# A change to a kernel

A Trainium2 kernel in Tile for eight cores. Each change is traced through the code before it is run; then its result is given, and at the end why.

## The inputs

From the reference program:

~~~python
kernel_name = 'mk_decoder_postln_d1_seqx_r8_f8d048'
~~~

The reference program's inputs, by name, type and shape, before any split over the cores:

~~~text
x: bfloat16 [32, 56, 128]
ctx_1024: bfloat16 [32, 1500, 128]
L0_attn_Wq: bfloat16 [128, 128]
L0_attn_Wk: bfloat16 [128, 128]
L0_attn_Wv: bfloat16 [128, 128]
L0_attn_Wo: bfloat16 [128, 128]
L0_attn_Ww1: bfloat16 [128, 8]
L0_attn_Ww2: bfloat16 [8, 128]
L0_attn_Wb: bfloat16 [128, 16]
L0_attn_Wf: bfloat16 [128, 16]
L0_attn_delta: bfloat16 [16]
L0_xattn_Wq: bfloat16 [128, 128]
L0_xattn_bq: bfloat16 [128]
L0_xattn_Wk: bfloat16 [128, 128]
L0_xattn_bk: bfloat16 [128]
L0_xattn_Wv: bfloat16 [128, 128]
L0_xattn_bv: bfloat16 [128]
L0_ffn_ln1_g: bfloat16 [128]
L0_ffn_ln1_b: bfloat16 [128]
L0_ffn_w_qkv: bfloat16 [128, 384]
L0_ffn_b_qkv: bfloat16 [384]
L0_ffn_w_o: bfloat16 [128, 128]
L0_ffn_b_o: bfloat16 [128]
L0_ffn_ln2_g: bfloat16 [128]
L0_ffn_ln2_b: bfloat16 [128]
L0_ffn_gate_w: bfloat16 [128, 8]
L0_ffn_gate_b: bfloat16 [8]
L0_ffn_W1: bfloat16 [8, 128, 512]
L0_ffn_b1: bfloat16 [8, 512]
L0_ffn_W2: bfloat16 [8, 512, 128]
L0_ffn_b2: bfloat16 [8, 128]
~~~

## The kernel

This version passes the check below.

~~~python
import contextlib
import numpy as np
import ml_dtypes
from concourse import mybir
BF = mybir.dt.bfloat16
F32 = mybir.dt.float32
AF = mybir.ActivationFunctionType
ALU = mybir.AluOpType
AX = mybir.AxisListType
NB = 4
S = 56
D = 128
H = 16
HD = 8
NK = 1500
KC = 12
E = 8
DFF = 512
BIG = -30000.0
SCALE_HD = HD ** -0.5
EPS = 1e-5
def input_shard_spec():
    c8 = ("core_a", "core_b", "hbm")
    return {"x": (c8, None, None), "ctx_1024": (c8, None, None)}
def _consts():
    p = np.arange(128)
    c = np.arange(64)
    nat = 8 * (c % 8) + c // 8
    perm = np.zeros((128, 128))
    sel112 = np.zeros((128, 128))
    for e in range(2):
        for cc in range(64):
            if nat[cc] < S:
                perm[e * S + nat[cc], e * 64 + cc] = 1.0
        for s in range(S):
            sel112[e * S + s, e * 64 + s] = 1.0
    head = p // HD
    bd = (head[:, None] == head[None, :]).astype(float)
    hm = (head[:, None] == np.arange(H)[None, :]).astype(float)
    t = nat[p % 64]
    valid = nat < S
    first = {
        "perm": perm,
        "ident": np.eye(128),
        "bd": bd,
        "hm": hm,
        "vinit": (p[:, None] % HD == np.arange(HD)[None, :]).astype(float),
        "ntri": -(t[:, None] <= nat[None, :]).astype(float),
    }
    second = {
        "causal": np.where((nat[None, :] > t[:, None]) | ~valid[None, :], BIG, 0.0),
        "onesblk": ((p[:, None] // 64) == (p[None, :] // 64)).astype(float),
        "sel112": sel112,
        "hm48": np.repeat(hm, 48, axis=1),
    }
    for e in range(HD):
        second["sel%d" % e] = bd * (p[None, :] % HD == e)
    for a in range(7):
        second["diag%d" % a] = np.eye(128) * (p % 8 == a)[:, None]
    for pp in range(2):
        for r in range(2):
            m = np.zeros((128, 112))
            for e in range(2):
                for s in range(r, S, 2):
                    m[e * 64 + s, (2 * pp + e) * (S // 2) + s // 2] = 1.0
            second["pr%d%d" % (pp, r)] = m
    out = []
    for blocks in (first, second):
        offs, o = {}, 0
        for k, v in blocks.items():
            offs[k] = (o, v.shape[1])
            o += v.shape[1]
        table = np.concatenate(list(blocks.values()), axis=1).astype(np.float32).astype(ml_dtypes.bfloat16)
        out.append((table, offs))
    return out
def kernel(tc, ins, outs):
    nc = tc.nc
    out = outs[0]
    V, A, G, T = nc.vector, nc.scalar, nc.gpsimd, nc.tensor
    tabs = _consts()
    with contextlib.ExitStack() as st:
        sb = st.enter_context(tc.sbuf_pool(name="sb", bufs=1))
        ps = st.enter_context(tc.psum_pool(name="ps", bufs=7))
        pw_ = st.enter_context(tc.psum_pool(name="pw", bufs=1))
        def bank(shape, dt=F32, name="bk"):
            return ps.tile(shape, dt, name=name, tag="bank")
        def sbt(shape, dt, name):
            return sb.tile(shape, dt, name=name)
        A.preload_act_table_set("natural_log_exp_and_others")
        def load(shape, name, src, eng=nc.sync, dt=BF):
            t = sbt(shape, dt, name)
            eng.dma_start(out=t[:], in_=src)
            return t
        def row(key, n=None, lo=0):
            v = ins[key][:] if n is None else ins[key][lo:lo + n]
            return v.rearrange("(o h) -> o h", o=1)
        def col(key, lo=0, n=128):
            return ins[key][lo:lo + n].rearrange("(d o) -> d o", o=1)
        xn = load([112, 2, D], "xn",
                  ins["x"][:, :, :].rearrange("b s d -> (b s) d").rearrange("(p r) d -> r p d", p=2))
        cdr = [nc.inline_tensor(tabs[k][0], name="ctab%d" % k) for k in range(2)]
        ct = [None, None]
        ct[0] = load(list(tabs[0][0].shape), "cst0", cdr[0][:, :], nc.scalar)
        Ww1 = load([128, 8], "Ww1", ins["L0_attn_Ww1"][:, :])
        Ww2 = load([8, 128], "Ww2", ins["L0_attn_Ww2"][:, :])
        Wb = load([128, 16], "Wb", ins["L0_attn_Wb"][:, :])
        Wk = load([128, 128], "Wk", ins["L0_attn_Wk"][:, :])
        Wq = load([128, 128], "Wq", ins["L0_attn_Wq"][:, :])
        Wf = load([128, 16], "Wf", ins["L0_attn_Wf"][:, :])
        dl = load([1, 16], "dl", row("L0_attn_delta"))
        Wv = load([128, 128], "Wv", ins["L0_attn_Wv"][:, :])
        ct[1] = load(list(tabs[1][0].shape), "cst1", cdr[1][:, :])
        xWq = load([128, 128], "xWq", ins["L0_xattn_Wq"][:, :])
        xWk = load([128, 128], "xWk", ins["L0_xattn_Wk"][:, :])
        xWv = load([128, 128], "xWv", ins["L0_xattn_Wv"][:, :])
        xbq = load([128, 1], "xbq", col("L0_xattn_bq"))
        ctx = []
        for pp in range(2):
            t = load([125, 2, KC, D], "ctx%d" % pp, ins["ctx_1024"][2 * pp:2 * pp + 2].rearrange("b (p c) d -> p b c d", c=KC))
            ctx += [t[:, 0], t[:, 1]]
        Wo = load([128, 128], "Wo", ins["L0_attn_Wo"][:, :])
        bvb = load([128, D], "bvb", row("L0_xattn_bv").broadcast_to([128, D]))
        wqkv = load([128, 384], "wqkv", ins["L0_ffn_w_qkv"][:, :])
        bq4b = sbt([128, 4], BF, "bq4b")
        V.memset(bq4b[:], 0.0)
        for i in range(4):
            nc.sync.dma_start(out=bq4b[32 * i:32 * i + 8, :], in_=ins["L0_ffn_b_qkv"][0:128].rearrange("(g i d) -> i d g", g=4, d=8)[i])
        bvc = load([128, 1], "bvc", col("L0_ffn_b_qkv", 256))
        w_o = load([128, 128], "w_o", ins["L0_ffn_w_o"][:, :])
        b_o = load([1, 128], "b_o", row("L0_ffn_b_o"))
        lnp = sbt([128, 4], BF, "lnp")
        for k, nm_ in enumerate(("ln1_g", "ln1_b", "ln2_g", "ln2_b")):
            nc.sync.dma_start(out=lnp[:, k:k + 1], in_=col("L0_ffn_" + nm_))
        gw = load([128, 8], "gw", ins["L0_ffn_gate_w"][:, :])
        gb = load([112, 8], "gb", row("L0_ffn_gate_b").broadcast_to([112, 8]))
        b1 = load([128, E, 4], "b1", ins["L0_ffn_b1"][:, :].rearrange("e (p c) -> p e c", c=4))
        b2 = load([8, 128], "b2", ins["L0_ffn_b2"][:, :])
        W1 = load([128, E, DFF], "W1", ins["L0_ffn_W1"][:, :, :].rearrange("e d f -> d e f"))
        W2 = load([128, E, 4, D], "W2", ins["L0_ffn_W2"][:, :, :].rearrange("e (p c) d -> p e c d", c=4))
        def C(k):
            for i in range(2):
                if k in tabs[i][1]:
                    o, n = tabs[i][1][k]
                    return ct[i][:, o:o + n]
        ident = C("ident")
        ones = sbt([1, 128], BF, "ones")
        V.memset(ones[:], 1.0)
        onesf = sbt([1, 128], F32, "onesf")
        V.memset(onesf[:], 1.0)
        eps5 = sbt([128, 1], F32, "eps5")
        V.memset(eps5[:], EPS)
        epsq = sbt([128, 1], F32, "epsq")
        V.memset(epsq[:], EPS * EPS)
        eps6 = sbt([128, 1], F32, "eps6")
        V.memset(eps6[:], 1e-6)
        with tc.manual_schedule(engines={mybir.EngineType.Pool, mybir.EngineType.DVE, mybir.EngineType.PE, mybir.EngineType.Activation}):
            prall = [sbt([128, 16, 2, 8, 8], BF, "prall%d" % p) for p in range(2)]
            QS = [sbt([128, 6 * 128 + 8], BF, "QS%d" % p) for p in range(2)]
            QSv = [q[:, 0:768].rearrange("p (k b i a) -> p k b i a", k=6, b=2, i=8) for q in QS]
            Vbd = [sbt([128, 2, 8, 2, 9], BF, "Vbd%d" % p) for p in range(2)]
            P1 = [sbt([128, H, 64], BF, "P1%d" % p) for p in range(2)]
            for p in range(2):
                G.memset(prall[p][:, 9:16], 0.0)
            for p in range(2):
                V.memset(QS[p][:], 0.0)
            WbE = sbt([128, H, HD], BF, "WbE")
            G.tensor_copy(WbE[:], Wb[:].unsqueeze(2).broadcast_to([128, H, HD]))
            for p in range(2):
                G.memset(Vbd[p][:], 0.0)
                for u in range(2):
                    G.memset(Vbd[p][64 * u:64 * u + 64, :, :, u, 8:9], 1.0)
            Stf = [sbt([128, 2560], BF, "St%d" % p) for p in range(2)]
            Stv = [t[:, 0:9 * 256].rearrange("p (u s b a) -> p u s b a", u=9, s=16, b=2) for t in Stf]
            for p in range(2):
                V.tensor_copy(Stv[p][:, 0, 0:8].rearrange("p s b a -> p s (b a)"), C("vinit").unsqueeze(2).broadcast_to([128, 8, 16]))
            for p in range(2):
                G.memset(prall[p][:, 0:9, :, :, 7].rearrange("p s b i -> p (s b) i"), 0.0)
            pw1 = bank([8, 128], F32, "pw1")
            T.matmul(pw1[:], Ww1[:], C("ident"), start=True, stop=True)
            w1T = sbt([8, 128], BF, "w1T")
            A.copy(w1T[:], pw1[:])
            pxT = bank([128, 2, 128], F32, "pxT")
            xT = sbt([128, NB, 64], BF, "xT")
            for pp in range(2):
                T.matmul(pxT[:, pp, :], xn[:, pp, :], C("perm")[0:112], start=True, stop=True)
            V.tensor_copy(xT[:, 0:2].rearrange("p b c -> p (b c)"), pxT[:, 0])
            A.copy(xT[:, 2:4].rearrange("p b c -> p (b c)"), pxT[:, 1])
            xTf = xT[:].rearrange("p b c -> p (b c)")
            pw12 = bank([128, 128], F32, "pw12")
            T.matmul(pw12[:], w1T[:], Ww2[:], start=True, stop=True)
            W12 = sbt([128, 128], BF, "W12")
            A.copy(W12[:], pw12[:])
            pz = bank([128, 288], F32, "pz")
            T.matmul(pz[:, 0:256], WbE[:].rearrange("p h d -> p (h d)"), xTf, start=True, stop=True)
            pw = bank([128, 256], F32, "pw")
            T.matmul(pw[:], W12[:], xTf, start=True, stop=True)
            fl = lambda t: t[:].rearrange("p b i a -> p (b i a)")
            wTa = sbt([128, NB, 8, 8], BF, "wT")
            bwa = sbt([128, NB, 8, 8], BF, "bw")
            qTa = sbt([128, NB, 8, 8], BF, "qT")
            sq = sbt([128, 256], BF, "sq")
            zc = sbt([128, 256], F32, "zc")
            ez = sbt([128, 256], F32, "ez")
            li = sbt([128, 256], F32, "li")
            az = sbt([128, 32], F32, "az")
            V.tensor_scalar(out=zc[:], in0=pz[:, 0:256], scalar1=-30.0, scalar2=None, op0=ALU.max)
            A.activation(sq[:], pw[:], AF.Square)
            A.activation(ez[:], zc[:], AF.Exp, scale=-1.0)
            V.tensor_copy(fl(wTa), pw[:])
            pss = bank([128, 256], F32, "pss")
            T.matmul(pss[:], C("bd"), sq[:], start=True, stop=True)
            V.tensor_scalar(out=ez[:], in0=ez[:], scalar1=1.0, scalar2=None, op0=ALU.add)
            V.scalar_tensor_tensor(out=li[:], in0=pss[:], scalar=1e-6, in1=ez[:], op0=ALU.add, op1=ALU.mult)
            A.activation(li[:], li[:], AF.Ln)
            A.activation(li[:], li[:], AF.Exp, scale=-1.0)
            pkq = bank([128, 2, 256], F32, "pkq")
            T.matmul(pkq[:, 0], Wk[:], xTf, start=True, stop=True)
            T.matmul(pkq[:, 1], Wq[:], xTf, start=True, stop=True)
            for pp in range(2):
                o = pz[:, 256 + 16 * pp:272 + 16 * pp]
                T.matmul(o, xT[:, 2 * pp:2 * pp + 2].rearrange("p b c -> p (b c)"), Wf[:], start=True, stop=False)
                T.matmul(o, ones[:], dl[:], start=False, stop=True)
            for pp in range(2):
                A.copy(Stf[pp][:, 384:384 + 8 * 272].rearrange("p (j x) -> p j x", x=272)[:, :, 0:16].rearrange("p j (b a) -> p j b a", b=2),
                       pkq[:, 0, 128 * pp:128 * pp + 128].rearrange("p (b j a) -> p j b a", b=2, j=8))
            A.mul(fl(qTa), pkq[:, 1], SCALE_HD)
            zf = pz[:, 256:288]
            A.activation(az[:], zf, AF.Abs)
            A.activation(az[:], az[:], AF.Exp, scale=-1.0)
            A.activation(az[:], az[:], AF.Ln, bias=1.0)
            lsb = sbt([128, 2, H], BF, "lsb")
            Rf = sbt([128, 2, H, 64], BF, "Rf")
            Lst = [[None, None], [None, None]]
            def logit_bank(pp, hh):
                L = bank([128, 8, 64], F32, "L")
                Lf = L[:].rearrange("p h j -> p (h j)")
                T.matmul(Lf, ident, C("causal").unsqueeze(1).broadcast_to([128, 8, 64]), start=True, stop=False, skip_group_check=True)
                T.matmul(Lf, C("onesblk"), Rf[:, pp, 8 * hh:8 * hh + 8, :].rearrange("p h j -> p (h j)"), start=False, stop=False, skip_group_check=True)
                Lst[pp][hh] = L
            def values(pp):
                pv = bank([128, 2, 128], F32, "pv")
                for e in range(2):
                    for u in range(2):
                        T.matmul(pv[64 * u:64 * u + 64, e, :], xT[:, 2 * pp + e, :], Wv[:], start=True, stop=True)
                for u in range(2):
                    A.copy(Vbd[pp][64 * u:64 * u + 64, :, :, u, 0:8],
                           pv[64 * u:64 * u + 64].rearrange("p b (k u d) -> p b k u d", u=2, d=8)[:, :, :, u, :])
            ctxT = [sbt([128, KC * 125], BF, "ctxT%d" % b) for b in range(NB)]
            Wqk = sbt([128, 128], BF, "Wqk")
            bqk = sbt([128, 1], F32, "bqk")
            WvT = sbt([128, 128], BF, "WvT")
            lng = sbt([128, 4], F32, "lng")
            b1f = sbt([128, E, 4], F32, "b1f")
            gwf = sbt([128, 8], F32, "gwf")
            gbf = sbt([112, 2, 8], F32, "gbf")
            identf = sbt([128, 128], F32, "identf")
            Wp = [sbt([128, 4, 4, 32], BF, "Wp%d" % k) for k in range(2)]
            bvB = sbt([128, 128], BF, "bvB")
            borb = sbt([128, 128], F32, "borb")
            bq4 = sbt([128, 4], F32, "bq4")
            Vb3 = [sbt([128, 2, 4, 2, 2, 9], BF, "Vb3%d" % p) for p in range(2)]
            P3 = [sbt([128, H, 64], BF, "P3%d" % p) for p in range(2)]
            def ctx_unit(b, g0):
                p = bank([128, 4, 128], BF, "pc")
                for c in range(4):
                    T.transpose(p[:, c, 0:125], ctx[b][:, g0 + c, :], ident[0:125, 0:125])
                A.copy(ctxT[b][:, g0 * 125:(g0 + 4) * 125].rearrange("p (c k) -> p c k", k=125), p[:, :, 0:125])
            units = [(b, 4 * g) for b in range(NB) for g in range(3)]
            def background():
                values(0)
                values(1)
                yield
                pWqk = bank([128, 129], F32, "pWqk")
                T.matmul(pWqk[:, 0:128], xWq[:], xWk[:], start=True, stop=True)
                T.matmul(pWqk[:, 128:129], xWk[:], xbq[:], start=True, stop=True)
                A.copy(Wqk[:], pWqk[:, 0:128])
                A.mul(bqk[:], pWqk[:, 128:129], D ** -0.5)
                pWv = bank([128, 128], BF, "pWv")
                T.transpose(pWv[:], xWv[:], ident)
                A.copy(WvT[:], pWv[:])
                for n in (2, 2, 2, 2, 2, 2):
                    for _ in range(n):
                        ctx_unit(*units.pop(0))
                    yield
                logit_bank(0, 0)
                logit_bank(0, 1)
                yield
            def late_prep():
                with tc.issue_after(last_pool[0].ins):
                    for k in range(2):
                        G.memset(Wp[k][:], 0.0)
                        src = wqkv[:, 128 * k:128 * k + 128].rearrange("p (g i d) -> p g i d", g=4, d=8)
                        if k == 0:
                            G.tensor_scalar(out=Wp[k][:, :, :, 0:8], in0=src, scalar1=SCALE_HD, scalar2=None, op0=ALU.mult)
                        else:
                            G.tensor_copy(Wp[k][:, :, :, 0:8], src)
                    G.tensor_scalar(out=bq4[:], in0=bq4b[:], scalar1=SCALE_HD, scalar2=None, op0=ALU.mult)
                    for p in range(2):
                        G.memset(Vb3[p][:], 0.0)
                        for u in range(2):
                            G.memset(Vb3[p][64 * u:64 * u + 64, :, :, :, u, 8:9], 1.0)
                        G.memset(P3[p][:], 0.0)
                    G.tensor_copy(bvB[:], bvc[:].broadcast_to([128, 128]))
                    G.tensor_copy(lng[:], lnp[:])
                    G.tensor_copy(identf[:], ident)
                    G.tensor_copy(gwf[:], gw[:])
                    G.tensor_copy(gbf[:], gb[:].unsqueeze(1).broadcast_to([112, 2, 8]))
                    G.tensor_copy(b1f[:], b1[:])
                yield
            def bias_prep():
                pbo = bank([128, 128], F32, "pbo")
                T.matmul(pbo[:], bvB[:], w_o[:], start=True, stop=False)
                T.matmul(pbo[:], ones[:], b_o[:], start=False, stop=True)
                A.copy(borb[:], pbo[:])
            warm_bank = pw_.tile([128, 512], F32, name="warm", tag="warm")
            def warm(t, reps=4):
                T.matmul(warm_bank[:, 0:128 * reps], C("bd"), t.unsqueeze(1).broadcast_to([128, reps, 128]), start=True, stop=True)
            def flip(PT, Pt, half):
                pT = bank([128, 4, 128], BF, "pT")
                for k in range(4):
                    h0 = 8 * half + 2 * k
                    T.transpose(pT[:, k, :], Pt[:, h0:h0 + 2, :].rearrange("p h j -> p (h j)"), ident)
                V.tensor_copy(PT[:, 4 * half:4 * half + 4], pT[:])
            def pv(pO, PT, Vb, half):
                for k in range(4 * half, 4 * half + 4):
                    for e in range(2):
                        T.matmul(pO[64 * e:64 * e + 64, k, :], PT[:, k, 64 * e:64 * e + 64],
                                 Vb[:, e, k].rearrange("p u d -> p (u d)"), start=True, stop=True)
            def ln_tiles(nm):
                return sbt([128, 6], F32, nm + "s"), sbt([128, 2], F32, nm + "m"), sbt([128, 2], F32, nm + "r")
            def rstd(o, mv, double=False):
                if double:
                    A.activation(o, mv[:, 1:2], AF.Ln, bias=epsq[:], scale=1.0 + EPS)
                else:
                    A.activation(o, mv[:, 1:2], AF.Ln, bias=eps5[:])
                A.activation(o, o, AF.Exp, scale=-0.5)
            def ln_apply(dst, r, m, rs, eng=None):
                (eng or V).tensor_scalar(out=dst, in0=r, scalar1=m, scalar2=rs, op0=ALU.subtract, op1=ALU.mult)
            x2 = sbt([128, 2, 128], F32, "x2")
            x3 = sbt([128, 2, 128], F32, "x3")
            xhi = sbt([128, 2, 128], BF, "xhi")
            xlo = sbt([128, 2, 128], BF, "xlo")
            h2T = sbt([128, 2, 112], BF, "h2T")
            h2Tf = sbt([128, 2, 112], F32, "h2Tf")
            last_pool = [None]
            def stream(pp):
                n_ = lambda s: "%s_%d" % (s, pp)
                wT, bw, qT = (t[:, 2 * pp:2 * pp + 2] for t in (wTa, bwa, qTa))
                pr = [sbt([128, 16, 2, 7], BF, n_("pr%d" % i)) for i in range(2)]
                tt = [sbt([128, 16, 2, 7], BF, n_("tt%d" % i)) for i in range(2)]
                def project(i):
                    n = 8 + i
                    wi = wT[:, :, i, 0:7].unsqueeze(1).broadcast_to([128, n, 2, 7])
                    V.tensor_tensor(out=pr[i % 2][:, 0:n], in0=Stv[pp][:, i, 0:n, :, 0:7], in1=wi, op=ALU.mult)
                    pd = bank([128, 16, 2, 7], F32, "pd")
                    T.matmul(pd[:, 0:n].rearrange("p s b a -> p (s b a)"), C("bd"), pr[i % 2][:, 0:n].rearrange("p s b a -> p (s b a)"), start=True, stop=True)
                    return pd
                pd = project(0)
                if pp == 1:
                    V.scalar_tensor_tensor(out=fl(bwa), in0=pw[:], scalar=2.0, in1=li[:], op0=ALU.mult, op1=ALU.mult)
                yield
                for i in range(8):
                    n = 8 + i
                    cur, nxt = Stv[pp][:, i], Stv[pp][:, i + 1]
                    bi = bw[:, :, i, 0:7].unsqueeze(1).broadcast_to([128, n, 2, 7])
                    qi = qT[:, :, i, 0:7].unsqueeze(1).broadcast_to([128, n + 1, 2, 7])
                    V.tensor_tensor(out=tt[i % 2][:, 0:n], in0=pd[:, 0:n], in1=bi, op=ALU.mult)
                    yield
                    V.tensor_tensor(out=nxt[:, 0:n, :, 0:7], in0=cur[:, 0:n, :, 0:7], in1=tt[i % 2][:, 0:n], op=ALU.subtract)
                    yield
                    if i < 7:
                        pd = project(i + 1)
                    yield
                    if i == 0:
                        if pp == 0:
                            V.scalar_tensor_tensor(out=lsb[:].rearrange("p a h -> p (a h)"), in0=zf, scalar=0.0, in1=az[:], op0=ALU.min, op1=ALU.subtract)
                        G.tensor_tensor(out=Rf[:, pp], in0=lsb[:, pp, :].unsqueeze(2).broadcast_to([128, H, 64]),
                                        in1=C("ntri").unsqueeze(1).broadcast_to([128, H, 64]), op=ALU.mult)
                    (V if i >= 6 else G).tensor_tensor(out=prall[pp][:, 0:n + 1, :, i, 0:7], in0=nxt[:, 0:n + 1, :, 0:7], in1=qi, op=ALU.mult)
                    if pp == 1:
                        next(bg, None)
                    yield
                fin = Stv[pp][:, 8]
                Pe = sbt([128, 2, 5, 8], BF, n_("Pe"))
                A.copy(Pe[:], fin[:, 0:8, :, 1:6].rearrange("p e b a -> p b a e"))
                yield
                pqt = bank([128, 2, 8, 8], F32, "pqt")
                for e in range(8):
                    T.matmul(pqt[:].rearrange("p b i a -> p (b i a)"), C("sel%d" % e), prall[pp][:, e].rearrange("p b i a -> p (b i a)"), start=(e == 0), stop=(e == 7))
                A.copy(QS[pp][:, 1:1 + 129 * 6].rearrange("p (k x) -> p k x", x=129)[:, :, 0:128].rearrange("p k (m a) -> p k m a", a=8)[:, :, :, 0],
                       pqt[:].rearrange("p b i a -> p a (b i)")[:, 1:7])
                PBD = sbt([128, 2, 5, H, 8], BF, n_("PBD"))
                for e in range(2):
                    V.tensor_tensor(out=PBD[:, e], in0=Pe[:, e].unsqueeze(2).broadcast_to([128, 5, H, 8]),
                                    in1=C("bd").rearrange("p (h e) -> p h e", e=8).unsqueeze(1).broadcast_to([128, 5, H, 8]), op=ALU.mult)
                yield
                Kx = sbt([128, 2, H, 8, 6], BF, n_("Kx"))
                for e in range(2):
                    last_pool[0] = (G if e * pp else V).tensor_tensor(out=Kx[:, e], in0=fin[:, 8:16, e, 0:6].unsqueeze(1).broadcast_to([128, H, 8, 6]),
                                    in1=C("hm48").rearrange("p (h j a) -> p h j a", j=8, a=6), op=ALU.mult)
                def cross(kb):
                    for hh in range(2):
                        L4 = Lst[pp][hh][:].rearrange("p h (j a) -> p h j a", a=8)
                        for e in range(2):
                            T.matmul(L4[64 * e:64 * e + 64, :, :, kb], QSv[pp][:, kb, e].rearrange("p i a -> p (i a)"), Kx[:, e, 8 * hh:8 * hh + 8, :, kb], start=False, stop=False, skip_group_check=True)
                def diag(a):
                    for hh in range(2):
                        L4 = Lst[pp][hh][:].rearrange("p h (j a) -> p h j a", a=8)
                        T.matmul(L4[:, :, :, a], C("diag%d" % a), Sa[:, 8 * hh:8 * hh + 8, :], start=False, stop=False, skip_group_check=True)
                psa = bank([128, 8, H], F32, "psa")
                Sa = sbt([128, H, 8], BF, n_("Sa"))
                for kb in range(4, -1, -1):
                    na = 5 - kb
                    pR = bank([128, 2, 8, na], F32, "pR")
                    for e in range(2):
                        T.matmul(pR[:, e], PBD[:, e, kb].rearrange("p h e -> p (h e)"), QSv[pp][:, kb + 1, e, :, kb + 2:7], start=True, stop=True)
                    A.copy(QSv[pp][:, kb, :, :, kb + 2:7], pR[:])
                    if kb == 4:
                        if pp == 1:
                            logit_bank(1, 0)
                            logit_bank(1, 1)
                        for j in range(8):
                            T.matmul(psa[:, j, :], prall[pp][:, 8 + j].rearrange("p b i a -> p (b i a)"), C("hm"), start=True, stop=True)
                        A.copy(Sa[:], psa[:].rearrange("p j h -> p h j"))
                    elif kb == 3:
                        for a in range(3):
                            diag(a)
                    elif kb == 2:
                        diag(3)
                        diag(4)
                        cross(5)
                    elif kb == 1:
                        diag(5)
                        diag(6)
                        cross(4)
                    else:
                        cross(3)
                        cross(2)
                        cross(1)
                    yield
                cross(0)
                warm(C("ident"))
                nm = sbt([128, 2, 8], BF, n_("nm"))
                for hh in range(2):
                    L = Lst[pp][hh]
                    L7 = L[:].rearrange("p h (i a) -> p h i a", a=8)[:, :, :, 0:7]
                    V.tensor_reduce(out=nm[:, hh, :], in_=L7, axis=AX.XY, op=ALU.max, negate=True)
                yield
                if pp == 1:
                    yield
                for hh in range(2):
                    T.matmul(Lst[pp][hh][:], ident, nm[:, hh, :].unsqueeze(2).broadcast_to([128, 8, 64]), start=False, stop=True, skip_group_check=True)
                    A.activation(P1[pp][:, 8 * hh:8 * hh + 8, :], Lst[pp][hh][:], AF.Exp)
                warm(C("ident"))
                yield
                PT = sbt([128, 8, 128], BF, n_("aPT"))
                flip(PT, P1[pp], 0)
                warm(C("ident"), 2)
                yield
                flip(PT, P1[pp], 1)
                warm(C("ident"), 2)
                if pp == 0:
                    yield
                yield
                pO = bank([128, 8, 18], F32, "pO")
                for half in range(2):
                    pv(pO, PT, Vbd[pp], half)
                rc = sbt([128, H], F32, n_("rc"))
                pO5 = pO[:].rearrange("p k (u d) -> p (k u) d", d=9)
                V.reciprocal(rc[:], pO5[:, :, 8])
                warm(PT[:, 7], 2)
                yield
                o1 = sbt([128, 128], BF, n_("o1"))
                V.tensor_tensor(out=o1[:].rearrange("p (h d) -> p h d", d=8), in0=pO5[:, :, 0:8],
                                in1=rc[:].unsqueeze(2).broadcast_to([128, 16, 8]), op=ALU.mult)
                yield
                if pp == 1:
                    bias_prep()
                py = bank([128, 128], F32, "py")
                T.matmul(py[:], C("sel112")[0:112], xn[:, pp, :], start=True, stop=False, skip_group_check=True)
                pt = bank([128, 128], BF, "pt")
                T.transpose(pt[:], o1[:], ident)
                oT = sbt([128, 2, 8, 8], BF, n_("oT"))
                A.copy(oT[:], pt[:].rearrange("p (e i a) -> p e a i", e=2, i=8))
                warm(o1[:], 2)
                yield
                for e in range(2):
                    T.matmul(py[64 * e:64 * e + 64, :], oT[:, e].rearrange("p a i -> p (a i)"), Wo[:], start=False, stop=True, skip_group_check=True)
                warm(oT[:].rearrange("p e a i -> p (e a i)"), 2)
                s6, mv, rs = ln_tiles(n_("l1"))
                V.bn_stats(out=s6[:], in_=py[:])
                yield
                V.bn_aggr(out=mv[:], in_=s6[:])
                rstd(rs[:, 0:1], mv)
                yield
                x1b = sbt([128, 128], BF, n_("x1b"))
                ln_apply(x1b[:], py[:], mv[:, 0:1], rs[:, 0:1])
                x1v = sbt([128, 128], F32, n_("x1v"))
                mr = sbt([128, 1], F32, n_("mr"))
                V.tensor_scalar(out=mr[:], in0=mv[:, 0:1], scalar1=rs[:, 0:1], scalar2=-1.0, op0=ALU.mult, op1=ALU.mult)
                A.activation(x1v[:], py[:], AF.Identity, scale=rs[:, 0:1], bias=mr[:])
                G.tensor_tensor(out=x1v[:], in0=x1v[:], in1=bvb[:], op=ALU.add)
                yield
                pt = bank([128, 128], BF, "pt")
                T.transpose(pt[:], x1b[:], ident)
                warm(x1b[:], 2)
                x1T = sbt([128, 128], BF, n_("x1T"))
                V.tensor_copy(x1T[:], pt[:])
                yield
                pqk = bank([128, 128], F32, "pqk")
                T.matmul(pqk[:], Wqk[:], x1T[:], start=True, stop=True)
                warm(x1T[:], 2)
                qk = sbt([128, 128], BF, n_("qk"))
                V.tensor_scalar(out=qk[:], in0=pqk[:], scalar1=D ** -0.5, scalar2=bqk[:], op0=ALU.mult, op1=ALU.add)
                yield
                m3 = sbt([128, 4], F32, n_("m3"))
                s3 = sbt([128, 4], F32, n_("s3"))
                P2 = sbt([128, NK], BF, n_("P2"))
                banks = []
                for c in range(3):
                    L = bank([128, 512], F32, "L2")
                    for e in range(2):
                        T.matmul(L[64 * e:64 * e + 64, 0:500], qk[:, e * 64:e * 64 + 64], ctxT[2 * pp + e][:, c * 500:c * 500 + 500], start=True, stop=True)
                    V.tensor_reduce(out=m3[:, c:c + 1], in_=L[:, 0:500], axis=AX.X, op=ALU.max, negate=False)
                    banks.append(L)
                V.tensor_reduce(out=m3[:, 3:4], in_=m3[:, 0:3], axis=AX.X, op=ALU.max, negate=True)
                for _ in range(2):
                    warm(C("ident"))
                yield
                PT2 = sbt([125, KC, 128], BF, n_("PT2"))
                for c in range(3):
                    if c == 1 and pp == 1:
                        yield
                    A.activation(P2[:, c * 500:c * 500 + 500], banks[c][:, 0:500], AF.Exp, bias=m3[:, 3:4], accum_out=s3[:, c:c + 1])
                    p = bank([125, 4, 128], BF, "pp2")
                    for u in range(4):
                        k = 4 * c + u
                        T.transpose(p[:, u, :], P2[:, k * 125:(k + 1) * 125], ident)
                    V.tensor_copy(PT2[:, 4 * c:4 * c + 4, :], p[:])
                    warm(C("ident"))
                rs2 = sbt([128, 1], F32, n_("rs2"))
                V.tensor_reduce(out=s3[:, 3:4], in_=s3[:, 0:3], axis=AX.X, op=ALU.add)
                V.reciprocal(rs2[:], s3[:, 3:4])
                yield
                pA = bank([128, 128], F32, "pA")
                for e in range(2):
                    for c in range(KC):
                        T.matmul(pA[:, 64 * e:64 * e + 64], ctx[2 * pp + e][:, c, :], PT2[:, c, 64 * e:64 * e + 64], start=(c == 0), stop=(c == KC - 1))
                AT = sbt([128, 128], BF, n_("AT"))
                V.tensor_copy(AT[:], pA[:])
                yield
                po2 = bank([128, 128], F32, "po2")
                T.matmul(po2[:], AT[:], WvT[:], start=True, stop=True)
                warm(AT[:], 2)
                r2 = sbt([128, 128], F32, n_("r2"))
                V.scalar_tensor_tensor(out=r2[:], in0=po2[:], scalar=rs2[:], in1=x1v[:], op0=ALU.mult, op1=ALU.add)
                yield
                s6, mv, rs = ln_tiles(n_("l2"))
                V.bn_stats(out=s6[:], in_=r2[:])
                yield
                V.bn_aggr(out=mv[:], in_=s6[:])
                rstd(rs[:, 1:2], mv, double=True)
                yield
                hb = sbt([128, 128], BF, n_("hb"))
                ln_apply(hb[:], r2[:], mv[:, 0:1], rs[:, 1:2])
                rstd(rs[:, 0:1], mv)
                yield
                pt = bank([128, 128], BF, "pt")
                T.transpose(pt[:], hb[:], ident)
                warm(hb[:], 2)
                hT = sbt([128, 128], BF, n_("hT"))
                V.tensor_scalar(out=hT[:], in0=pt[:], scalar1=lng[:, 0:1], scalar2=lng[:, 1:2], op0=ALU.mult, op1=ALU.add)
                yield
                q4 = sbt([128, 4, 128], BF, n_("q4"))
                k4 = sbt([128, 4, 128], BF, n_("k4"))
                pa = bank([128, 4, 128], F32, "pa")
                pc = bank([128, 4, 128], F32, "pc4")
                for g in range(4):
                    T.matmul(pa[:, g, :], Wp[0][:, g].rearrange("p i d -> p (i d)"), hT[:], start=True, stop=True)
                V.tensor_tensor(out=q4[:], in0=pa[:], in1=bq4[:].unsqueeze(2).broadcast_to([128, 4, 128]), op=ALU.add)
                for g in range(4):
                    T.matmul(pc[:, g, :], Wp[1][:, g].rearrange("p i d -> p (i d)"), hT[:], start=True, stop=True)
                A.copy(k4[:], pc[:])
                ln_apply(x2[:, pp], r2[:], mv[:, 0:1], rs[:, 0:1])
                x2b = sbt([128, 128], F32, n_("x2b"))
                G.tensor_tensor(out=x2b[:], in0=x2[:, pp], in1=borb[:], op=ALU.add)
                yield
                nm3 = sbt([128, 4, 4], BF, n_("nm3"))
                P3v = P3[pp][:].rearrange("p (i g) j -> p i g j", i=4)
                Lb = [bank([128, 4, 64], F32, "L3") for i in range(4)]
                for g in range(4):
                    for i in range(4):
                        r0 = 32 * i
                        for e in range(2):
                            T.matmul(Lb[i][64 * e:64 * e + 64, g, :], q4[r0:r0 + 32, g, e * 64:e * 64 + 64], k4[r0:r0 + 32, g, e * 64:e * 64 + 64],
                                     start=(g == 0), stop=False, skip_group_check=True, tile_position=(r0, 64 * e))
                for i in range(4):
                    V.tensor_reduce(out=nm3[:, i], in_=Lb[i][:, :, 0:S], axis=AX.X, op=ALU.max, negate=True)
                warm(C("ident"), 2)
                yield
                for i in range(4):
                    T.matmul(Lb[i][:], ident, nm3[:, i].unsqueeze(2).broadcast_to([128, 4, 64]), start=False, stop=True, skip_group_check=True)
                    A.activation(P3v[:, i, :, 0:S], Lb[i][:, :, 0:S], AF.Exp)
                pv3 = bank([128, 2, 128], F32, "pv")
                for e in range(2):
                    for u in range(2):
                        T.matmul(pv3[64 * u:64 * u + 64, e, :], hT[:, e * 64:e * 64 + 64], wqkv[:, 256:384], start=True, stop=True)
                for e in range(2):
                    for u in range(2):
                        A.copy(Vb3[pp][64 * u:64 * u + 64, e, :, :, u, 0:8],
                               pv3[64 * u:64 * u + 64, e].rearrange("p (k u i d) -> p u i k d", u=2, i=4, d=8)[:, u])
                yield
                PT = sbt([128, 8, 128], BF, n_("bPT"))
                flip(PT, P3[pp], 0)
                yield
                flip(PT, P3[pp], 1)
                yield
                pO = bank([128, 8, 18], F32, "pO")
                for half in range(2):
                    pv(pO, PT, Vb3[pp][:].rearrange("p b i k u d -> p b (i k) u d"), half)
                warm(PT[:, 7], 2)
                pO6 = pO[:].rearrange("p k (u d) -> p (k u) d", d=9)
                rc3 = sbt([128, H], F32, n_("rc3"))
                V.reciprocal(rc3[:], pO6[:, :, 8])
                yield
                o3 = sbt([128, 128], BF, n_("o3"))
                V.tensor_tensor(out=o3[:].rearrange("p (g i d) -> p i g d", g=4, d=8), in0=pO6[:, :, 0:8].rearrange("p (i g) d -> p i g d", i=4),
                                in1=rc3[:].rearrange("p (i g) -> p i g", i=4).unsqueeze(3).broadcast_to([128, 4, 4, 8]), op=ALU.mult)
                yield
                pt = bank([128, 128], BF, "pt")
                T.transpose(pt[:], o3[:], ident)
                warm(o3[:], 2)
                o3T = sbt([128, 128], BF, n_("o3T"))
                V.tensor_copy(o3T[:], pt[:])
                yield
                py3 = bank([128, 128], F32, "py3")
                T.matmul(py3[:], o3T[:], w_o[:], start=True, stop=True)
                warm(o3T[:], 2)
                V.tensor_tensor(out=x3[:, pp], in0=py3[:], in1=x2b[:], op=ALU.add)
                yield
                s6, mv, rs = ln_tiles(n_("l4"))
                V.bn_stats(out=s6[:], in_=x3[:, pp])
                yield
                V.bn_aggr(out=mv[:], in_=s6[:])
                rstd(rs[:, 0:1], mv)
                warm(o3T[:])
                warm(o3T[:])
                yield
                h2 = sbt([128, 128], F32, n_("h2"))
                ln_apply(h2[:], x3[:, pp], mv[:, 0:1], rs[:, 0:1])
                yield
                ptf = bank([128, 2, 64], F32, "ptf")
                T.transpose(ptf[:].rearrange("p e s -> p (e s)"), h2[:], identf[:])
                A.activation(h2T[:, pp].rearrange("p (e s) -> p e s", e=2), ptf[:, :, 0:S], AF.Identity, scale=lng[:, 2:3], bias=lng[:, 3:4])
                V.tensor_scalar(out=h2Tf[:, pp].rearrange("p (e s) -> p e s", e=2), in0=ptf[:, :, 0:S], scalar1=lng[:, 2:3], scalar2=lng[:, 3:4], op0=ALU.mult, op1=ALU.add)
                x23 = sbt([128, 128], F32, n_("x23"))
                G.tensor_tensor(out=x23[:], in0=x2[:, pp], in1=x3[:, pp], op=ALU.add)
                G.tensor_copy(xhi[:, pp], x23[:])
                G.tensor_tensor(out=xlo[:, pp], in0=x23[:], in1=xhi[:, pp], op=ALU.subtract)
                yield
            bg = background()
            live = [stream(0), stream(1)]
            def advance(rounds):
                for _ in range(rounds):
                    for s in list(live):
                        if next(s, True):
                            live.remove(s)
            advance(33)
        with tc.manual_schedule(engines={mybir.EngineType.PE, mybir.EngineType.DVE, mybir.EngineType.Activation}):
            advance(3)
            for _ in late_prep():
                pass
            while live:
                advance(1)
        h2Tv = h2T[:].rearrange("p a c -> p (a c)")
        h2Tr = h2Tf[:].rearrange("p a (c r) -> p r (a c)", r=2)
        W1v = W1[:].rearrange("p e (f c) -> p e c f", c=4)
        hids = [sbt([128, 4, 224], BF, "hid%d" % e) for e in range(E)]
        m8 = sbt([112, 2, 8], F32, "m8")
        lg = sbt([112, 2, 8], F32, "lg")
        dg = sbt([112, 2, 8], F32, "dg")
        kg = sbt([112, 2, 8], F32, "kg")
        sg = sbt([112, 2], F32, "sg")
        ew = sbt([112, 2, 8], F32, "ew")
        ewT = sbt([8, 2, 112], BF, "ewT")
        acc = sbt([112, 2, 128], F32, "acc")
        def first_layer(e, n_dve):
            for c2 in range(2):
                ph = bank([128, 2, 224], F32, "ph")
                for u in range(2):
                    T.matmul(ph[:, u, :], W1v[:, e, 2 * c2 + u, :], h2Tv, start=True, stop=True)
                for u in range(2):
                    c = 2 * c2 + u
                    if c < 4 - n_dve:
                        A.activation(hids[e][:, c, :], ph[:, u, :], AF.Relu, bias=b1f[:, e, c:c + 1])
                    else:
                        V.tensor_scalar(out=hids[e][:, c, :], in0=ph[:, u, :], scalar1=b1f[:, e, c:c + 1], scalar2=0.0, op0=ALU.add, op1=ALU.max)
        def second_layer(e, prev):
            po = (pw_ if e % 2 else ps).tile([112, 2, 128], F32, name="po", tag="warm" if e % 2 else "bank")
            hv = hids[e][:].rearrange("f c (p r) -> f c r p", r=2)
            for r in range(2):
                for c in range(4):
                    T.matmul(po[:, r, :], hv[:, c, r], W2[:, e, c, :], start=(c == 0), stop=(c == 3))
            for r in range(2):
                V.scalar_tensor_tensor(out=acc[:, r, :], in0=po[:, r, :], scalar=ew[:, r, e:e + 1], in1=prev[:, r, :], op0=ALU.mult, op1=ALU.add)
        with tc.manual_schedule(engines={mybir.EngineType.PE, mybir.EngineType.DVE, mybir.EngineType.Activation}):
            first_layer(0, 0)
            pg = bank([112, 2, 8], F32, "pg")
            for r in range(2):
                T.matmul(pg[:, r, :], h2Tr[:, r], gwf[:], start=True, stop=True)
            V.tensor_tensor(out=lg[:], in0=pg[:], in1=gbf[:], op=ALU.add)
            for r in range(2):
                V.max(out=m8[:, r, :], in_=lg[:, r, :])
            V.tensor_tensor(out=dg[:], in0=lg[:], in1=m8[:, :, 0:1].broadcast_to([112, 2, 8]), op=ALU.subtract)
            V.tensor_tensor(out=kg[:], in0=lg[:], in1=m8[:, :, 1:2].broadcast_to([112, 2, 8]), op=ALU.is_ge)
            A.activation(dg[:], dg[:], AF.Exp)
            first_layer(1, 2)
            V.tensor_tensor(out=dg[:], in0=dg[:], in1=kg[:], op=ALU.mult)
            V.tensor_reduce(out=sg[:], in_=dg[:], axis=AX.X, op=ALU.add)
            V.reciprocal(sg[:], sg[:])
            V.tensor_tensor(out=ew[:], in0=dg[:], in1=sg[:].unsqueeze(2).broadcast_to([112, 2, 8]), op=ALU.mult)
            pb2 = bank([112, 2, 128], F32, "pb2")
            for r in range(2):
                for pp in range(2):
                    for k, xx in enumerate((xhi, xlo)):
                        T.matmul(pb2[:, r, :], C("pr%d%d" % (pp, r)), xx[:, pp], start=(pp == 0 and k == 0 and r == 0), stop=False, skip_group_check=True)
            first_layer(2, 2)
            first_layer(3, 2)
            pe_ = pw_.tile([8, 2, 112], F32, name="pe", tag="warm")
            for r in range(2):
                T.transpose(pe_[:, r, :], ew[:, r, :], identf[0:112, 0:112])
            V.tensor_copy(ewT[:], pe_[:])
            for r in range(2):
                T.matmul(pb2[:, r, :], ewT[:, r], b2[:], start=False, stop=True, skip_group_check=True)
            A.copy(acc[:], pb2[:])
            second_layer(0, acc)
            for e in range(4, E):
                first_layer(e, 1 if e < 5 else 0)
                second_layer(e - 3, acc)
            for e in range(E - 3, E):
                second_layer(e, acc)
            yb = sbt([112, 2, 128], BF, "yb")
            s6 = sbt([112, 2, 6], F32, "s6")
            mv = sbt([112, 2, 2], F32, "mv")
            rsf = sbt([112, 2], F32, "rsf")
            for r in range(2):
                V.bn_stats(out=s6[:, r], in_=acc[:, r])
            for r in range(2):
                V.bn_aggr(out=mv[:, r], in_=s6[:, r])
            A.activation(rsf[:], mv[:, :, 1], AF.Ln, bias=eps5[0:112])
            A.activation(rsf[:], rsf[:], AF.Exp, scale=-0.5)
            for r in range(2):
                ln_apply(yb[:, r, :], acc[:, r], mv[:, r, 0:1], rsf[:, r:r + 1])
        every = sbt([112, 8, 256], BF, "every")
        with tc.collective(replica_groups=[list(range(8))], shared_outs=[every[:]], sems=1) as cc:
            (recv,) = cc.sems
            cc.remote_dma_broadcast_einops(every[:], yb[:].rearrange("p a d -> p (a d)"), remote_sem=recv, repeat="R p f -> S p R f")
            cc.wait_inc(recv, 16, acquire=[every[:]])
        ov = out[:, :, :].rearrange("b s d -> (b s) d").rearrange("(c p r) d -> p c (r d)", c=8, r=2)
        nc.sync.dma_start(out=ov, in_=every[:])
~~~

## The check

Each version is built for the chip and then run in the instruction-level simulator with its race detector on. The run must end, and the outputs must be finite and agree with the reference within bounds. A version can fail by a data race, a semaphore race, a deadlock, NaN or inf, wrong values, a read of memory that it has not written, or a refusal by the build. The simulator fills memory that was never written with NaN and refuses most reads of bytes that still belong to an earlier tile. Tile gives a tile its slot at its first write; tiles of one tag take their slots in the order in which the code first writes them, while other ready work may be reordered; a deadlock over slots is found when the kernel is built.

## Change 1, to the kernel above

~~~diff
--- before.py
+++ after.py
@@ -19,6 +19,7 @@
 BIG = -30000.0
 SCALE_HD = HD ** -0.5
 EPS = 1e-5
+LEAD = 2
 def input_shard_spec():
     c8 = ("core_a", "core_b", "hbm")
     return {"x": (c8, None, None), "ctx_1024": (c8, None, None)}
@@ -278,12 +279,17 @@
                 pWv = bank([128, 128], BF, "pWv")
                 T.transpose(pWv[:], xWv[:], ident)
                 A.copy(WvT[:], pWv[:])
-                for n in (2, 2, 2, 2, 2, 2):
+                for n in (2, 2, 3, 3):
                     for _ in range(n):
                         ctx_unit(*units.pop(0))
                     yield
+                ctx_unit(*units.pop(0))
                 logit_bank(0, 0)
                 logit_bank(0, 1)
+                yield
+                ctx_unit(*units.pop(0))
+                logit_bank(1, 0)
+                logit_bank(1, 1)
                 yield
             def late_prep():
                 with tc.issue_after(last_pool[0].ins):
@@ -416,9 +422,6 @@
                         T.matmul(pR[:, e], PBD[:, e, kb].rearrange("p h e -> p (h e)"), QSv[pp][:, kb + 1, e, :, kb + 2:7], start=True, stop=True)
                     A.copy(QSv[pp][:, kb, :, :, kb + 2:7], pR[:])
                     if kb == 4:
-                        if pp == 1:
-                            logit_bank(1, 0)
-                            logit_bank(1, 1)
                         for j in range(8):
                             T.matmul(psa[:, j, :], prall[pp][:, 8 + j].rearrange("p b i a -> p (b i a)"), C("hm"), start=True, stop=True)
                         A.copy(Sa[:], psa[:].rearrange("p j h -> p h j"))
@@ -446,8 +449,6 @@
                     L7 = L[:].rearrange("p h (i a) -> p h i a", a=8)[:, :, :, 0:7]
                     V.tensor_reduce(out=nm[:, hh, :], in_=L7, axis=AX.XY, op=ALU.max, negate=True)
                 yield
-                if pp == 1:
-                    yield
                 for hh in range(2):
                     T.matmul(Lst[pp][hh][:], ident, nm[:, hh, :].unsqueeze(2).broadcast_to([128, 8, 64]), start=False, stop=True, skip_group_check=True)
                     A.activation(P1[pp][:, 8 * hh:8 * hh + 8, :], Lst[pp][hh][:], AF.Exp)
@@ -459,8 +460,6 @@
                 yield
                 flip(PT, P1[pp], 1)
                 warm(C("ident"), 2)
-                if pp == 0:
-                    yield
                 yield
                 pO = bank([128, 8, 18], F32, "pO")
                 for half in range(2):
@@ -474,8 +473,6 @@
                 V.tensor_tensor(out=o1[:].rearrange("p (h d) -> p h d", d=8), in0=pO5[:, :, 0:8],
                                 in1=rc[:].unsqueeze(2).broadcast_to([128, 16, 8]), op=ALU.mult)
                 yield
-                if pp == 1:
-                    bias_prep()
                 py = bank([128, 128], F32, "py")
                 T.matmul(py[:], C("sel112")[0:112], xn[:, pp, :], start=True, stop=False, skip_group_check=True)
                 pt = bank([128, 128], BF, "pt")
@@ -529,7 +526,7 @@
                 yield
                 PT2 = sbt([125, KC, 128], BF, n_("PT2"))
                 for c in range(3):
-                    if c == 1 and pp == 1:
+                    if c:
                         yield
                     A.activation(P2[:, c * 500:c * 500 + 500], banks[c][:, 0:500], AF.Exp, bias=m3[:, 3:4], accum_out=s3[:, c:c + 1])
                     p = bank([125, 4, 128], BF, "pp2")
@@ -667,9 +664,13 @@
                             live.remove(s)
             advance(33)
         with tc.manual_schedule(engines={mybir.EngineType.PE, mybir.EngineType.DVE, mybir.EngineType.Activation}):
+            for _ in range(LEAD):
+                next(live[0])
             advance(3)
             for _ in late_prep():
                 pass
+            advance(8)
+            bias_prep()
             while live:
                 advance(1)
         h2Tv = h2T[:].rearrange("p a c -> p (a c)")
@@ -695,16 +696,19 @@
                         A.activation(hids[e][:, c, :], ph[:, u, :], AF.Relu, bias=b1f[:, e, c:c + 1])
                     else:
                         V.tensor_scalar(out=hids[e][:, c, :], in0=ph[:, u, :], scalar1=b1f[:, e, c:c + 1], scalar2=0.0, op0=ALU.add, op1=ALU.max)
-        def second_layer(e, prev):
+        def second_layer(e):
             po = (pw_ if e % 2 else ps).tile([112, 2, 128], F32, name="po", tag="warm" if e % 2 else "bank")
             hv = hids[e][:].rearrange("f c (p r) -> f c r p", r=2)
             for r in range(2):
                 for c in range(4):
                     T.matmul(po[:, r, :], hv[:, c, r], W2[:, e, c, :], start=(c == 0), stop=(c == 3))
             for r in range(2):
-                V.scalar_tensor_tensor(out=acc[:, r, :], in0=po[:, r, :], scalar=ew[:, r, e:e + 1], in1=prev[:, r, :], op0=ALU.mult, op1=ALU.add)
+                if e == 0:
+                    V.tensor_scalar(out=acc[:, r, :], in0=po[:, r, :], scalar1=ew[:, r, 0:1], scalar2=None, op0=ALU.mult)
+                else:
+                    V.scalar_tensor_tensor(out=acc[:, r, :], in0=po[:, r, :], scalar=ew[:, r, e:e + 1], in1=acc[:, r, :], op0=ALU.mult, op1=ALU.add)
         with tc.manual_schedule(engines={mybir.EngineType.PE, mybir.EngineType.DVE, mybir.EngineType.Activation}):
-            first_layer(0, 0)
+            first_layer(0, 1)
             pg = bank([112, 2, 8], F32, "pg")
             for r in range(2):
                 T.matmul(pg[:, r, :], h2Tr[:, r], gwf[:], start=True, stop=True)
@@ -714,7 +718,7 @@
             V.tensor_tensor(out=dg[:], in0=lg[:], in1=m8[:, :, 0:1].broadcast_to([112, 2, 8]), op=ALU.subtract)
             V.tensor_tensor(out=kg[:], in0=lg[:], in1=m8[:, :, 1:2].broadcast_to([112, 2, 8]), op=ALU.is_ge)
             A.activation(dg[:], dg[:], AF.Exp)
-            first_layer(1, 2)
+            first_layer(1, 1)
             V.tensor_tensor(out=dg[:], in0=dg[:], in1=kg[:], op=ALU.mult)
             V.tensor_reduce(out=sg[:], in_=dg[:], axis=AX.X, op=ALU.add)
             V.reciprocal(sg[:], sg[:])
@@ -725,20 +729,21 @@
                     for k, xx in enumerate((xhi, xlo)):
                         T.matmul(pb2[:, r, :], C("pr%d%d" % (pp, r)), xx[:, pp], start=(pp == 0 and k == 0 and r == 0), stop=False, skip_group_check=True)
             first_layer(2, 2)
-            first_layer(3, 2)
-            pe_ = pw_.tile([8, 2, 112], F32, name="pe", tag="warm")
+            second_layer(0)
+            pe_ = bank([8, 2, 112], F32, "pe")
             for r in range(2):
                 T.transpose(pe_[:, r, :], ew[:, r, :], identf[0:112, 0:112])
             V.tensor_copy(ewT[:], pe_[:])
+            first_layer(3, 1)
+            second_layer(1)
             for r in range(2):
                 T.matmul(pb2[:, r, :], ewT[:, r], b2[:], start=False, stop=True, skip_group_check=True)
-            A.copy(acc[:], pb2[:])
-            second_layer(0, acc)
+            V.tensor_tensor(out=acc[:], in0=pb2[:], in1=acc[:], op=ALU.add)
             for e in range(4, E):
                 first_layer(e, 1 if e < 5 else 0)
-                second_layer(e - 3, acc)
-            for e in range(E - 3, E):
-                second_layer(e, acc)
+                second_layer(e - 2)
+            for e in range(E - 2, E):
+                second_layer(e)
             yb = sbt([112, 2, 128], BF, "yb")
             s6 = sbt([112, 2, 6], F32, "s6")
             mv = sbt([112, 2, 2], F32, "mv")
~~~

### Trace

1. Hunks in order.
 - `LEAD = 2`: a module constant.
 - `background()`: context units become 2, 2, 3, 3, then one with `logit_bank(0, *)` and one with `logit_bank(1, *)`. Tag `bank`, 7 slots.
 - kb==4: the two `logit_bank(1, *)` calls leave `stream`.
 - Three skew changes drop `if pp == 1: yield` and `if pp == 0: yield`, and make `if c: yield` apply to both streams.
 - `bias_prep()` leaves `stream(1)`.
 - Driver: two extra `next(live[0])`, later `advance(8)` and `bias_prep()`.
 - Experts: `second_layer(e)` starts `acc` from `po`; `pe_` moves from tag `warm` to `bank`; `pb2` is added into `acc` by DVE; the DVE shares and pipeline distance change.

2. Does `background` still run out fully? `units` holds 4*3 = 12, and 2+2+3+3+1+1 = 12. `next(bg, None)` fires once per i in stream 1, 8 times. Call 1 is `values`, call 2 is the weight products plus 2 units, calls 3 to 5 are 2, 3, 3 units. Call 6 (i=5) makes L(0,0), L(0,1); call 7 (i=6) makes L(1,0), L(1,1); call 8 ends the generator. All twelve `ctxT` pieces are written.

3. Are the inputs of the early logit banks written by then? `logit_bank` reads `causal`, `onesblk` (DMA-loaded `ct[1]`) and `Rf[:, pp]`. `Rf` is written under `if i == 0` in each stream, and `lsb` in stream 0 just before. Calls at i=5 and i=6 come after both. `Lst[1]` is filled at i=6, and its first reader is `diag(0)` in kb==3, so the name exists. Each L is a full bank begun with `start=True`, then accumulated; no other group shares its bank, so the zero-region rule on the Trainium skill's PSUM page is not touched.

4. Slots around i=5 to 7. At call 7 the unit's `pc` is copied out before the L tiles are written. Tiles still needed later: pd of stream 0, pd of stream 1, L(0,0), L(0,1), L(1,0), then L(1,1): 6 of 7. Even counting `pc`, the total is 7. At i=7 no `project` runs and both pd tiles are consumed. Four L tiles then cross into the second schedule block.

5. Stream positions. The first `yield` plus 8*4 makes 33, so `advance(33)` ends both loops. The two lead steps run stream 0's 34 (`Pe`) and 35 (`pqt`, `QS`, `PBD`). `advance(3)` then runs stream 0's 36 (Kx, kb=4), 37, 38, and stream 1's 34, 35, 36. Is `last_pool[0]` right at `late_prep`? Stream 1's step 36 assigns it last, with e=1: `(G if e * pp else V)` is G. The Pool instructions are queued behind a Pool instruction that is already traced, as before.

6. Slots with four L tiles held: `pqt`, `pR`, `psa` each have their copy in the same step. Within kb==4, `pR` is copied before `psa` is written. The trace-order peak is 4+1, or 4+2 if the preceding tile is still draining. Any drain waits only for work already earlier on every fixed queue.

7. Moved `bias_prep`. After `advance(8)` stream 0 has ended step 46 (39 kb=1, 40 kb=0, 41 `nm`, 42 exp, 43 and 44 flips, 45 `pO`, 46 `o1`); stream 1 has ended 44. `pbo` needs one slot: stream 0's `pO` was read for the last time by `o1`, and all L tiles have had their exp. `bvB` is written by `late_prep`, earlier in the trace. `borb` is read in `x2b`, stream 0's step 63, well after. No unwritten read follows.

8. Could the wider stages exceed seven slots? Stream 0's 47 writes `py`, last read in 50. Step 53 takes three L2 banks; stream 1 is then at 51 with one `pt`. Steps 54, 55, 56 each retire one L2 bank and use one `pp2`. Stream 1 takes its three L2 at 53, while stream 0 has finished 55 with one L2 left: 4, then 5 with `pp2` of 56. Step 63 takes `pa`, `pc4`. Step 64 takes four L3; stream 1 is at 62 with one `pt`. In 65 all four L3 get their `A.activation` before `pv3` is written. Stream 1's four L3 come beside stream 0's 66, and its `pO` of 68 beside stream 1's 66. At the last trip stream 0 ends two rounds early and is removed from `live`. The two four-bank sets never meet.

9. Do the streams share SBUF under the new skew? Scratch names pass through `n_`, so they differ by `pp`; `x2`, `x3`, `xhi`, `h2T` are sliced by `pp`. `warm_bank` is only written, by TensorE, in order.

10. `first_layer(0, 1)`, also e=1 and e=3: at c2=1, ScalarE reads `ph[:, 0]` and VectorE reads `ph[:, 1]` in one bank. The Trainium skill's PSUM page makes two reads by different engines in one bank and quadrant a collision. Is it ordered? Tile serializes any pair of engines on one bank within a tensor, so a semaphore goes between those two reads. Both engines follow trace order, so that wait closes no cycle.

11. Experts' slots: `pb2` is held from its first matmul until the DVE add. Beside it come `ph`, `po`, `pe_`, one after another, each consumed in trace order. Tag `warm`: the last `warm(...)` precedes `second_layer(1)`, whose `po` takes the single slot; e=3, 5, 7 follow after the accumulation of the previous one.

12. Is `acc` initialized before it is read? `second_layer(0)` writes both r halves with `V.tensor_scalar(out=acc[:, r, :], ... scalar1=ew[:, r, 0:1]`; `ew` is written before on DVE. `second_layer(1)` adds; then `V.tensor_tensor(out=acc[:], in0=pb2[:], in1=acc[:], op=ALU.add)` has one PSUM and one SBUF input, which is legal. `pb2` is complete: the `ewT` matmuls precede, and `ewT` is copied from `pe_` before. Experts: 0, 1, then e-2 = 2, 3, 4, 5, then 6, 7: each once, each after its `first_layer`. The sum equals the former one in fp32, in another order only.

13. Weighing: no place leaves an open fault. The riskiest new item is holding four logit banks from i=6 onward. It is closed by `if i < 7:` before `project`, which stops new pd tiles, and by the immediate `A.copy` after `pR` and `psa`. The forecast is that the build finds slots and the values agree.

Verdict before the run: it passes the check (chance of passing: 91 in 100).

### Result

The version passed the check.

## Why change 1 passed

A near version deadlocked:

~~~text
concourse.bass_interp.DeadlockException: Deadlock detected!
Tile L3_1132 (needed by I-1139, InstMatmult from kernel.py::592) is waiting for a slot of tag 'bank' of pool 'ps' (bufs=7); all of that tag's slots are held by L3_1087, L3_1088, L3_1089, L3_1090, L3_1129, L3_1130, L3_1131.
If the tiles on a line above must be live at the same time, raise bufs= for their tag or give some of them another tag.
Core 0, ins I-1140, InstMatmult from kernel.py::592 deadlocked waiting for instruction I-1139, InstMatmult from kernel.py::592 to start in instruction I-1140
[cut]
~~~

From that version to this one:

~~~diff
--- before.py
+++ after.py
@@ -20,5 +20,5 @@
 SCALE_HD = HD ** -0.5
 EPS = 1e-5
-LEAD = 0
+LEAD = 2
 def input_shard_spec():
     c8 = ("core_a", "core_b", "hbm")
~~~

The place that decides is `Lb = [bank([128, 4, 64], F32, "L3") for i in range(4)]`. One stream takes four `bank` slots in a step and gives them back in its next step, with `A.activation(P3v[:, i, :, 0:S], Lb[i][:, :, 0:S], AF.Exp)`. The tag has 7 slots, so both streams cannot be in that step in one round.

This change makes the yield counts of the two streams equal, by dropping the `pp` conditions. Only `for _ in range(LEAD): next(live[0])` then separates them. With `LEAD = 2`, stream 0 writes its L3 tiles in its 64th step while stream 1 runs its 62nd. Stream 1 writes its own four when stream 0 is in its 66th, after the exps of the 65th.

With `LEAD = 0`, stream 0 writes four and stream 1 writes four in the same round, before any exp of stream 0 in trace order: 8 against 7. The message shows this: L3_1087 to L3_1090 and L3_1129 to L3_1131 hold the slots, and L3_1132 waits. The matmuls that precede those exps come later on the manually scheduled PE, so they stand behind I-1139, as does I-1140, which the message places on the same L3 matmul line. The slot rule comes from the message.

In the kernel before the change, the uneven yields put stream 1 one step behind at the L3 tiles (its L2 tiles still came in the same round as stream 0's); stream 0 runs first in each round, so its exps came first.

On a chip. No chip run of this version is shown, and a pass in the simulator leaves that open.

The trace in hindsight. Step 8 decided it. Its count gives `pa` and `pc4` in step 63, four L3 in 64, the exps in 65, and stream 1's L3 beside stream 0's 66; the yields recount to the same numbers. Its words "The two four-bank sets never meet" hold with `LEAD = 2`, and the near version's message shows them meeting at 0. Step 13 ranked the four logit banks as the riskiest item, although they peak at 6, or 7 with `pc`, while the L3 pair would need 8 without the lead. The result settles that seven slots are enough at the places counted in steps 4, 6, 8 and 11, when the kernel is built; no run with a lead of 1 is shown.

To carry over. When interleaved streams share a slot tag and a change evens out their yields, find the step that holds the most slots across a yield, and count both streams there at the offset that remains, in the order in which the driver advances them.
